# A change to a kernel

A Trainium2 kernel in raw Bass. Each change is traced through the code before it is run; then its result is given, and at the end why.

## The inputs

The reference program's inputs, by name, type and shape:

~~~text
x: float32 [4, 256, 256]
ctx_512: float32 [4, 256, 64]
g_xattn: float32 [1]
g_ffn: float32 [1]
L0_xattn_W0: float32 [8, 64, 32]
L0_xattn_a_self0: float32 [8, 32]
L0_xattn_a_neigh0: float32 [8, 32]
L0_xattn_b0: float32 [8, 32]
L0_xattn_W1: float32 [8, 256, 32]
L0_xattn_a_self1: float32 [8, 32]
L0_xattn_a_neigh1: float32 [8, 32]
L0_xattn_b1: float32 [8, 32]
L0_ffn_w_router: float32 [8, 256]
L0_ffn_wg: float32 [8, 640, 256]
L0_ffn_wu: float32 [8, 640, 256]
L0_ffn_wd: float32 [8, 256, 640]
L0_ffn_sg: float32 [2, 640, 256]
L0_ffn_su: float32 [2, 640, 256]
L0_ffn_sd: float32 [2, 256, 640]
~~~

## The kernel

This version passes the check below. Parts that the changes do not touch are left out, as marked.

~~~python
from contextlib import ExitStack
import concourse.bass as bass
from concourse import mybir
F32 = mybir.dt.float32
BF16 = mybir.dt.bfloat16
U32 = mybir.dt.uint32
I32 = mybir.dt.int32
ALU = mybir.AluOpType
ACT = mybir.ActivationFunctionType
AX = mybir.AxisListType
P = 128
B, N, D = 4, 256, 256
F_IN = 64
HEADS, FO = 8, 32
E, NSH, I = 8, 2, 640
T = B * N
HV = N // P
TT = T // P
KC = D // P
IC = I // P
TOPK = 2
SLOT_TILES = TOPK * TT + E - 1
REGION = T + P
REGIONS = E + 1
ROW = D + 8
W_COL, ID_COL = D, D + 1
QUAD = 4
UNITS = HV * HEADS // QUAD
LAYERS = 2
LEAK = 0.2
MASK = 1e10
EPS = 1e-5
BIG = 3.0e38
GU = 2 * I
W_EXP = KC * GU + IC * D
GATE_CHUNKS = ((0, 256), (256, 256), (512, 128))
PARTS = 3
SIDES = 2
PART_ROWS = 32 * PARTS
RAMPS = 12
PIECES = NSH * IC
DOWNS = ((0, 0), (0, 1), (1, 0), (1, 1))
SLOTS_IN = 6
PEELED = 4
ROUTED_LOOPS = (SLOT_TILES - 1 - PEELED) // SLOTS_IN
N_PARAMS = 2 * LAYERS * D + LAYERS * D + 2
ORDER = ((0, 0), (1, 0), (0, 1), (2, 0), (1, 1), (3, 0), (2, 1), (3, 1))
TIGHT = tuple(L for L in range(1, len(ORDER) - 1) if ORDER[L + 1] == (ORDER[L - 1][0], 1))
STREAM = len(ORDER)
ALL_UNITS = STREAM * UNITS
PAIR = 2
FILL_UNITS = 2 * UNITS
FILL_AT = tuple(UNITS * (ORDER.index((n, 1)) + 2) for n in range(PAIR))
ROUTE_AT = (22, 28)
AHEAD = 3
def layers_before(L, layer):
    return sum(1 for n, l in ORDER[:max(L, 0)] if l == layer)
def fill_pieces(w):
    for n, at in enumerate(FILL_AT):
        if at <= w < at + FILL_UNITS:
            return n, (2 * (w - at), 2 * (w - at) + 1)
    return None, ()
def gate_col(i):
    c0, cw = GATE_CHUNKS[i * P // 256]
    return 2 * c0 + i * P - c0, 2 * c0 + cw + i * P - c0
def build(nc, x, ctx_t, w0, w1, params, w_router, w_experts, slots, out):
    with ExitStack() as stack:
        def sb(name, shape, dt=F32):
            return stack.enter_context(nc.sbuf_tensor(name, shape, dt))[(slice(None),) * len(shape)]
        def bank(name, shape, dt=F32):
            return stack.enter_context(nc.psum_tensor(name, shape, dt))[(slice(None),) * len(shape)]
        def sem(name):
            return stack.enter_context(nc.semaphore(name))
        weights = sb("weights", [P, (E + NSH) * W_EXP])
        rows = [[sb(f"rows{c}{k}", [P, HV, ROW]) for k in range(TOPK)] for c in range(PAIR)]
        x_norm_t = [sb(f"x_norm_t{c}", [P, KC, N]) for c in range(PAIR)]
        att_exp = sb("att_exp", [P, HV, D])
        ident = sb("ident", [P, P])
        router_w = sb("router_w", [P, KC, E])
        tanh_gates = sb("tanh_gates", [P, 2])
        hidden = sb("hidden", [P, NSH * IC * N])
        hid_shared = hidden.rearrange("p (e i n) -> p e i n", e=NSH, i=IC)
        hid = hidden[:, 0:2 * I].rearrange("p (s i) -> p s i", s=2)
        hid_t = hidden[:, 2 * I:4 * I].rearrange("p (s i n) -> p s i n", s=2, i=IC)
        gate_tanh = sb("gate_tanh", [P, 3, N])
        gate_silu = sb("gate_silu", [P, 3, N])
        y_sb = sb("y_sb", [P, HV, D])
        tile_in = sb("tile_in", [P, SLOTS_IN, ROW])
        tile_t = sb("tile_t", [P, 2, KC, P])
        w1_sb = sb("w1_sb", [P, KC, D])
        wa_sb = sb("wa_sb", [P, 1 + KC, PART_ROWS])
        LATE = 4
        scratch_at = [(E - LATE) * W_EXP]
        def carve(shape, dt=F32):
            n = 1
            for s in shape[1:]:
                n *= s
            n = n if dt == F32 else (n + 1) // 2
            a = scratch_at[0]
            scratch_at[0] = a + n
            assert scratch_at[0] <= E * W_EXP
            v = weights[:, a:a + n]
            if dt != F32:
                v = v.bitcast(dt)
            if len(shape) == 3:
                v = v.rearrange("p (a b) -> p a b", a=shape[1])
            return v
        x_in = [carve([P, HV, D]) if n < PAIR else sb(f"x_in{n}", [P, HV, D]) for n in range(B)]
        spare_in = tile_in.rearrange("p s r -> p (s r)")
        spare_t = tile_t.rearrange("p s k n -> p (s k n)")
        mask = [carve([P, HV, D]) for n in range(PAIR)] + [
            spare_in[:, n * HV * D:(n + 1) * HV * D].rearrange("p (h d) -> p h d", h=HV) for n in range(B - PAIR)]
        ctx_sb = [carve([P, N]) for c in range(PAIR)]
        w0_sb = carve([P, D])
        params_sb = carve([P, N_PARAMS])
        pick_self = carve([P, HEADS, N], BF16)
        pick_neigh = carve([P, HEADS, P], BF16)
        feat = [carve([P, HV, D]) for c in range(PAIR)]
        parts_t = [carve([P, N], BF16) for c in range(PAIR)]
        rest = carve([P, N])
        logits = carve([P, AHEAD, QUAD * N])
        probs_t = carve([P, 2, QUAD * HV * P])
        neg_max = carve([P, AHEAD, QUAD])
        sums = carve([P, PAIR, HV * HEADS])
        o_inv = carve([P, HV * HEADS])
        stats = [carve([P, HV, 8]) for c in range(PAIR)]
        att = carve([P, HV, D])
        elu = [carve([P, HV, D]) for c in range(PAIR)]
        h0_t = [carve([P, KC, N]) for n in range(PAIR)] + [
            v.rearrange("p (k n) -> p k n", k=KC) for v in (spare_in[:, 2 * HV * D:3 * HV * D], spare_t)]
        wa_prod = att_exp
        a_of = params_sb[:, 0:2 * LAYERS * D].rearrange("p (l s h f) -> p l s h f", l=LAYERS, s=SIDES, h=HEADS)
        bias_of = params_sb[:, 2 * LAYERS * D:3 * LAYERS * D].rearrange("p (l d) -> p l d", l=LAYERS)
        gates = params_sb[:, 3 * LAYERS * D:3 * LAYERS * D + 2]
        ps_z = bank("ps_z", [P, 2, 512])
        ps_pt = bank("ps_pt", [P, QUAD * HV * P])
        ps_y = ps_pt.rearrange("p (h c d) -> p h c d", h=HV, c=PAIR)
        ps_f = bank("ps_f", [P, 512])
        ps_t = bank("ps_t", [P, 512])
        ps_o = bank("ps_o", [P, 512])
        ps_gu = bank("ps_gu", [P, 512])
        ps_chunk = (ps_gu, ps_z[:, 0, :], ps_z[:, 1, :])
        ld_w, ld_w1, ld_params = sem("ld_w"), sem("ld_w1"), sem("ld_params")
        ld_x = [sem(f"ld_x{n}") for n in range(B)]
        ld_ctx = [sem(f"ld_ctx{c}") for c in range(PAIR)]
        ld_shared = sem("ld_shared")
        ld_expert = [sem(f"ld_expert{e}") for e in range(E)]
        const_step, ident_ready = sem("const_step"), sem("ident_ready")
        pick8_ready, pick_ready, ramp_ready = sem("pick8_ready"), sem("pick_ready"), sem("ramp_ready")
        gates_ready, wa_step, wa_ready = sem("gates_ready"), sem("wa_step"), sem("wa_ready")
        dstep, bn_ready, var_ready, inv_ready, mask_ready = sem("dstep"), sem("bn_ready"), sem("var_ready"), sem("inv_ready"), sem("mask_ready")
        pool_passed = sem("pool_passed")
        node_scores, feat_ready, feat_copied, parts_ready = sem("node_scores"), sem("feat_ready"), sem("feat_copied"), sem("parts_ready")
        z_ready, z_copied, bent_ready, max_ready = sem("z_ready"), sem("z_copied"), sem("bent_ready"), sem("max_ready")
        probs_ready, probs_turned = sem("probs_ready"), sem("probs_turned")
        probs_copied = sem("probs_copied")
        o_ready, o_read, att_ready, exp_ready = sem("o_ready"), sem("o_read"), sem("att_ready"), sem("exp_ready")
        h0_ready, h0_turned, h0_copied = sem("h0_ready"), sem("h0_turned"), sem("h0_copied")
        x_norm_ready, x_norm_turned, x_norm_copied = sem("x_norm_ready"), sem("x_norm_turned"), sem("x_norm_copied")
        rows_copied, router_ready, router_exped = sem("rows_copied"), sem("router_ready"), sem("router_exped")
        both_ready, ranks_ready, sent_ready, st_rows = sem("both_ready"), sem("ranks_ready"), sem("sent_ready"), sem("st_rows")
        gu_ready, tanh_ready, silu_ready, hid_ready = sem("gu_ready"), sem("tanh_ready"), sem("silu_ready"), sem("hid_ready")
        y_ready, y_saved, st_base = sem("y_ready"), sem("y_saved"), sem("st_base")
        fill_step, st_fill, table_ready = sem("fill_step"), sem("st_fill"), sem("table_ready")
        r_gu, r_tanh, r_silu, r_hid = sem("r_gu"), sem("r_tanh"), sem("r_silu"), sem("r_hid")
        r_ht, r_htc, r_y, r_ysb = sem("r_ht"), sem("r_htc"), sem("r_y"), sem("r_ysb")
        r_ld = [sem(f"r_ld{i}") for i in range(SLOTS_IN)]
        r_xt, r_xtc, r_add = sem("r_xt"), sem("r_xtc"), sem("r_add")
        w_exp = weights.rearrange("p (e w) -> p e w", e=E + NSH)
        router_exp = sb("router_exp", [P, HV, E])
        score_r = sb("score_r", [P, HV, E])
        sel = sb("sel", [P, TOPK, HV * E])
        both_bf = sb("both_bf", [P, HV * E], BF16)
        tmp_r = sb("tmp_r", [P, HV * E])
        best = sb("best", [P, TOPK, HV])
        top_r = sb("top_r", [P, HV])
        before = sb("before", [P, HV * E])
        next_row = sb("next_row", [P, E])
        pos_f = sb("pos_f", [P, TOPK, HV])
        pos = sb("pos", [P, PAIR, TOPK, HV], U32)
        token_id = sb("token_id", [P, HV])
        fill_r = sb("fill_r", [P, E])
        tiles_r = sb("tiles_r", [P, 3, E])
        cmp_r = sb("cmp_r", [P, SLOT_TILES * E])
        start_r = sb("start_r", [P, SLOT_TILES])
        expert_f = sb("expert_f", [P, SLOT_TILES])
        expert_i = sb("expert_i", [P, SLOT_TILES], I32)
        row_i = sb("row_i", [P, SLOT_TILES], I32)
        ramp_pri = sb("ramp_pri", [P, E])
        ramp_region = sb("ramp_region", [P, E])
        ramp_128 = sb("ramp_128", [P, TT])
        ramp_tile = sb("ramp_tile", [P, SLOT_TILES])
        pick8 = sb("pick8", [P, SIDES, HEADS])
        below = sb("below", [P, P], BF16)
        ones_bf = sb("ones_bf", [P, P], BF16)
        minus_half = sb("minus_half", [P, HV])
        pad_row = sb("pad_row", [P, ROW])
        zero_row = sb("zero_row", [P, D])
        block = stack.enter_context(nc.Block())
        @block.sync
        def _(sp):
            def load_ctx(n):
                sp.dma_start(ctx_sb[n % PAIR][0:F_IN, :], ctx_t[n]).then_inc(ld_ctx[n % PAIR], 16)
            def load_x(n):
                sp.dma_start(x_in[n], x[n * N:(n + 1) * N, :].rearrange("(h p) d -> p h d", p=P)).then_inc(ld_x[n], 16)
            sp.dma_start(params_sb, params.rearrange("(o d) -> o d", o=1).to_broadcast([P, N_PARAMS])).then_inc(ld_params, 16)
            for n in range(PAIR):
                load_ctx(n)
                load_x(n)
            for n in range(PAIR, B):
                load_x(n)
            for n in range(PAIR, B):
                sp.wait_ge(feat_ready, n - PAIR + 1)
                load_ctx(n)
            sp.dma_start(w_exp[:, E:E + NSH, :], w_experts[E:E + NSH].rearrange("e p w -> p e w")).then_inc(ld_shared, 16)
            sp.wait_ge(fill_step, 3)
            fill = pad_row.rearrange("p (o r) -> p o r", o=1).to_broadcast([P, REGION // P, ROW])
            for e in range(REGIONS):
                sp.dma_start(slots[e * REGION:(e + 1) * REGION, :].rearrange("(k p) r -> p k r", p=P), fill).then_inc(st_fill, 16)
            sp.dma_start(out[T:T + P, :], zero_row).then_inc(st_fill, 16)
            for e in range(E - LATE):
                sp.dma_start(w_exp[:, e, :], w_experts[e]).then_inc(ld_expert[e], 16)
            sp.wait_ge(x_norm_ready, HV * B)
            for e in range(E - LATE, E):
                sp.dma_start(w_exp[:, e, :], w_experts[e]).then_inc(ld_expert[e], 16)
            sp.wait_ge(st_rows, 16 * TOPK * TT)
            sp.wait_ge(table_ready, 1)
            def load_tile(j, slot):
                row = sp.value_load(row_i[0:1, bass.ds(j, 1)], min_val=0, max_val=REGION * REGIONS - P)
                sp.dma_start(tile_in[:, slot, :], slots[bass.ds(row, P), :]).then_inc(r_ld[slot], 16)
            for j in range(SLOTS_IN):
                load_tile(j, j)
            FULL = SLOT_TILES // SLOTS_IN - 1
            with sp.Fori(1, 1 + FULL) as q:
                for s in range(SLOTS_IN):
                    j = SLOTS_IN * q + s
                    sp.wait_ge(r_add, 16 * (j - SLOTS_IN + 1))
                    load_tile(j, s)
            for j in range(SLOTS_IN * (1 + FULL), SLOT_TILES):
                sp.wait_ge(r_add, 16 * (j - SLOTS_IN + 1))
                load_tile(j, j % SLOTS_IN)
            sp.wait_ge(r_add, 16 * SLOT_TILES)
        @block.gpsimd
        def _(pool):
            pool.memset(ident, 0.0).then_inc(const_step, 1)
            pool.memset(pick8, 0.0).then_inc(const_step, 1)
            pool.memset(wa_sb, 0.0).then_inc(const_step, 1)
            pool.memset(minus_half, -0.5).then_inc(const_step, 1)
            pool.wait_ge(const_step, 4)
            pool.affine_select(out=ident, in_=ident, compare_op=ALU.not_equal, fill=1.0, base=0,
                               pattern=[[-1, P]], channel_multiplier=1).then_inc(ident_ready, 1)
            for part in range(PARTS):
                if part > 0:
                    pool.wait_ge(pick8_ready, SIDES * part)
# ... lines 255 to 276 left out
            def power(nth, c):
                pool.wait_ge(var_ready, nth + 1)
                pool.tensor_tensor(stats[c][:, :, 7:8], stats[c][:, :, 7:8], minus_half.rearrange("p (a o) -> p a o", o=1),
                                   ALU.pow).then_inc(inv_ready, 1)
            def copy_rows(n, c):
                pool.wait_ge(x_norm_ready, HV * n + HV)
                pool.sem_inc(pool_passed, 1)
                pool.tensor_copy(rows[c][1][:, :, 0:D], rows[c][0][:, :, 0:D]).then_inc(rows_copied, 1)
            def send_rows(n, c):
                pool.wait_ge(sent_ready, n + 1)
                pool.sem_inc(pool_passed, 1)
                for k in range(TOPK):
                    for half in range(HV):
                        pool.indirect_dma_start(
                            out=slots, out_offset=bass.IndirectOffsetOnAxis(ap=pos[:, c, k, half:half + 1], axis=0),
                            in_=rows[c][k][:, half, :], in_offset=None).then_inc(st_rows, 16)
# ... lines 293 to 303 left out
            def add_tile(j, slot, y_slot):
                pool.wait_ge(r_ysb, j + 1)
                pool.sem_inc(pool_passed, 1)
                pool.indirect_dma_start(
                    out=out, out_offset=bass.IndirectOffsetOnAxis(ap=tile_in[:, slot, ID_COL:ID_COL + 1].bitcast(U32), axis=0),
                    in_=y_sb[:, y_slot, :], in_offset=None, compute_op=ALU.add).then_inc(r_add, 16)
                pool.wait_ge(r_add, 16 * (j + 1))
# ... lines 311 to 316 left out
        def _(pe):
# ... lines 318 to 357 left out
            def turn(w):
                pe.wait_ge(probs_ready, w + 1)
                if w > 0:
                    pe.wait_ge(probs_copied, w)
                for i in range(QUAD * HV):
                    mm = pe.transpose(ps_pt[:, i * P:(i + 1) * P], logits[:, w % AHEAD, i * P:(i + 1) * P], ident)
                mm.then_inc(probs_turned, 1)
# ... lines 365 to 381 left out
            def turn_rows(src, done):
                for half in range(HV):
                    for k in range(KC):
                        mm = pe.transpose(ps_t[:, (k * HV + half) * P:(k * HV + half + 1) * P],
                                          src[:, half, k * P:(k + 1) * P], ident)
                mm.then_inc(done, 1)
            def turn_h0(n):
                pe.wait_ge(h0_ready, n + 1)
                turn_rows(elu[ORDER.index((n, 0)) % PAIR], h0_turned)
            def turn_x_norm(n):
                pe.wait_ge(x_norm_ready, HV * (n + 1))
                turn_rows(rows[n % PAIR][0], x_norm_turned)
            def router(n):
                pe.wait_ge(x_norm_copied, n + 1)
                if n > 0:
                    pe.wait_ge(router_exped, n)
                for half in range(HV):
                    for k in range(KC):
                        mm = pe.matmul(ps_f[:, half * E:(half + 1) * E], x_norm_t[n % PAIR][:, k, half * P:(half + 1) * P],
                                       router_w[:, k, :], start=(k == 0), stop=(k == KC - 1))
                mm.then_inc(router_ready, 1)
            def ranks(n, dst):
                pe.wait_ge(both_ready, n + 1)
                first, second = both_bf[:, 0:E], both_bf[:, E:2 * E]
                pe.matmul(dst[:, 0:E], below, first, start=True, stop=True)
                pe.matmul(dst[:, E:2 * E], below, second, start=True, stop=False)
                pe.matmul(dst[:, E:2 * E], ones_bf, first, start=False, stop=True)
                pe.matmul(dst[:, 2 * E:3 * E], ones_bf, first, start=True, stop=False)
                pe.matmul(dst[:, 2 * E:3 * E], ones_bf, second, start=False, stop=True).then_inc(ranks_ready, 1)
            def gate_up(n, i, dst):
                base = (E + i // IC) * W_EXP
                for part, col in enumerate(gate_col(i % IC)):
                    for k in range(KC):
                        a = base + k * GU + col
                        mm = pe.matmul(dst[:, part * N:(part + 1) * N], weights[:, a:a + P],
                                       x_norm_t[n % PAIR][:, k, :], start=(k == 0), stop=(k == KC - 1))
                mm.then_inc(gu_ready, 1)
            def down(n, half, e, dst):
                for i in range(IC):
                    a = (E + e) * W_EXP + KC * GU + i * D
                    mm = pe.matmul(dst, hid_shared[:, e, i, half * P:(half + 1) * P], weights[:, a:a + D],
                                   start=(e == 0 and i == 0), stop=(e == NSH - 1 and i == IC - 1))
                if half == HV - 1 and e == NSH - 1:
                    mm.then_inc(y_ready, 1)
# ... lines 426 to 447 left out
            for w in range(ALL_UNITS):
# ... lines 449 to 453 left out
                after_tight = L in TIGHT and u == 3
                if w in ROUTE_AT:
                    pe.wait_ge(feat_copied, min(L + 2, STREAM))
                    router(filled)
# ... lines 458 to 481 left out
                if tight:
                    scores(w + 2)
                if w - 1 in ROUTE_AT:
                    ranks(filled, ps_f)
            for n in range(PAIR, B):
# ... lines 487 to 517 left out
            def turn_in(q, r):
                j = SLOTS_IN * q + r
                pe.wait_ge(r_ld[r % SLOTS_IN], 16 * (q + r // SLOTS_IN + 1))
                if not isinstance(j, int) or j >= 1:
                    pe.wait_ge(r_xtc, j)
                for k in range(KC):
                    mm = pe.transpose(ps_t[:, k * P:(k + 1) * P], tile_in[:, r % SLOTS_IN, k * P:(k + 1) * P], ident)
                mm.then_inc(r_xt, 1)
            def gate_chunk(q, r, c, off):
                j = SLOTS_IN * q + r
                c0, cw = GATE_CHUNKS[c]
                if c == 0:
                    pe.wait_ge(r_xtc, j + 1)
                if not isinstance(j, int) or j >= 1:
                    pe.wait_ge(r_hid, 3 * j + c - 2)
                for k in range(KC):
                    mm = pe.matmul(ps_chunk[c][:, 0:2 * cw], tile_t[:, r % 2, k, :],
                                   weights[:, bass.ds(off + (k * GU + 2 * c0), 2 * cw)],
                                   start=(k == 0), stop=(k == KC - 1))
                mm.then_inc(r_gu, 1)
            def expert_at(q, r):
                e = pe.value_load(expert_i[0:1, bass.ds(SLOTS_IN * q + r, 1)], min_val=0, max_val=E - 1)
                return e * W_EXP
            def turn_hidden(q, r):
                j = SLOTS_IN * q + r
                pe.wait_ge(r_hid, 3 * j + 3)
                if not isinstance(j, int) or j >= 1:
                    pe.wait_ge(r_htc, j)
                for i in range(IC):
                    mm = pe.transpose(ps_pt[:, i * P:(i + 1) * P], hid[:, r % 2, i * P:(i + 1) * P], ident)
                mm.then_inc(r_ht, 1)
            def down_tile(q, r):
                j = SLOTS_IN * q + r
                off = expert_at(q, r)
                pe.wait_ge(r_htc, j + 1)
                if not isinstance(j, int) or j >= 1:
                    pe.wait_ge(r_ysb, j)
                for i in range(IC):
                    mm = pe.matmul(ps_o[:, 0:D], hid_t[:, r % 2, i, :],
                                   weights[:, bass.ds(off + (KC * GU + i * D), D)], start=(i == 0), stop=(i == IC - 1))
                mm.then_inc(r_y, 1)
# ... lines 559 to 584 left out
        def _(act):
# ... lines 586 to 595 left out
            def copy_features(L):
                act.wait_ge(feat_ready, L + 1)
                if L >= PAIR:
                    act.wait_ge(o_ready, L - PAIR + 1)
                act.activation(feat[L % PAIR].rearrange("p a d -> p (a d)"), ps_f, ACT.Copy).then_inc(feat_copied, 1)
            def copy_scores(w):
                act.wait_ge(z_ready, w + 1)
                act.activation(logits[:, w % AHEAD, :], ps_z.rearrange("p a n -> p (a n)"), ACT.Copy).then_inc(z_copied, 1)
            def exponent(w):
                L, u = w // UNITS, w % UNITS
                act.wait_ge(max_ready, w + 1)
                for i in range(QUAD):
                    v = logits[:, w % AHEAD, i * N:(i + 1) * N]
                    s = u * QUAD + i
                    ins = act.activation(v, v, ACT.Exp, bias=neg_max[:, w % AHEAD, i:i + 1], scale=-1.0,
                                         accum_out=sums[:, L % PAIR, s:s + 1])
                ins.then_inc(probs_ready, 1)
            def copy_turned(w):
                act.wait_ge(probs_turned, w + 1)
                act.activation(probs_t[:, w % 2, :], ps_pt, ACT.Copy).then_inc(probs_copied, 1)
            def elu_exponent(L):
                act.wait_ge(att_ready, L + 1)
                act.activation(att_exp, att, ACT.Exp).then_inc(exp_ready, 1)
            def copy_h0(n):
                act.wait_ge(h0_turned, n + 1)
                act.activation(h0_t[n].rearrange("p k n -> p (k n)"), ps_t, ACT.Copy).then_inc(h0_copied, 1)
            def copy_x_norm(n):
                act.wait_ge(x_norm_turned, n + 1)
                act.activation(x_norm_t[n % PAIR].rearrange("p k n -> p (k n)"), ps_t, ACT.Copy).then_inc(x_norm_copied, 1)
            def router_exponent(n):
                act.wait_ge(router_ready, n + 1)
                if n > 0:
                    act.wait_ge(both_ready, n)
                act.activation(router_exp, ps_f[:, 0:HV * E].rearrange("p (a e) -> p a e", a=HV), ACT.Exp, scale=-1.0).then_inc(router_exped, 1)
            def tanh_piece(n, i, s):
                act.wait_ge(gu_ready, PIECES * n + i + 1)
                act.activation(gate_tanh[:, s, :], ps_chunk[s][:, 0:N], ACT.Tanh, scale=0.5).then_inc(tanh_ready, 1)
            def store_base(n):
                act.wait_ge(y_saved, n + 1)
                act.dma_start(out[n * N:(n + 1) * N, :].rearrange("(h p) d -> p h d", p=P), y_sb).then_inc(st_base, 16)
# ... lines 636 to 640 left out
            for w in range(ALL_UNITS):
                L, u = w // UNITS, w % UNITS
                filled, pieces = fill_pieces(w)
                tight = L in TIGHT and u == 2
                if w in ROUTE_AT:
                    router_exponent(filled)
                if w + 2 < ALL_UNITS and not tight:
# ... lines 648 to 685 left out
            def copy_in(q, r):
                act.wait_ge(r_xt, SLOTS_IN * q + r + 1)
                act.activation(tile_t[:, r % 2, :, :].rearrange("p a b -> p (a b)"), ps_t[:, 0:D], ACT.Copy).then_inc(r_xtc, 1)
# ... lines 689 to 710 left out
        def _(dve):
            count = [0]
            def link(ins):
                count[0] += 1
                ins.then_inc(dstep, 1)
                dve.wait_ge(dstep, count[0])
# ... lines 717 to 737 left out
            def normalise(src, c, nth):
                for half in range(HV):
                    dve.bn_stats(stats[c][:, half, 0:6], src[:, half, :]).then_inc(bn_ready, 1)
                dve.wait_ge(bn_ready, HV * (nth + 1))
                for half in range(HV):
                    ins = dve.bn_aggr(stats[c][:, half, 6:8], stats[c][:, half, 0:6])
                link(ins)
                dve.tensor_scalar(stats[c][:, :, 7:8], stats[c][:, :, 7:8], EPS, None, ALU.add).then_inc(var_ready, 1)
                dve.wait_ge(inv_ready, nth + 1)
            def make_mask(n):
                c = n % PAIR
                dve.wait_ge(ld_x[n], 16)
                normalise(x_in[n], c, n)
                for half in range(HV):
                    ins = dve.tensor_scalar(mask[n][:, half, :], x_in[n][:, half, :], stats[c][:, half, 6:7], stats[c][:, half, 7:8],
                                            ALU.subtract, ALU.mult)
                link(ins)
                dve.tensor_scalar(mask[n], mask[n], 1.0, MASK, ALU.subtract, ALU.mult).then_inc(mask_ready, 1)
            def split_scores(L):
                dve.wait_ge(node_scores, L + 1)
                v, z = parts_t[L % PAIR], ps_t[0:PART_ROWS, 0:N]
                link(dve.tensor_copy(v[0:PART_ROWS, :], z))
                link(dve.tensor_tensor(rest[0:PART_ROWS, :], z, v[0:PART_ROWS, :], ALU.subtract))
                link(dve.tensor_copy(v[0:64, :], rest[0:64, :]))
                dve.tensor_tensor(v[0:32, :], rest[0:32, :], v[0:32, :], ALU.subtract).then_inc(parts_ready, 1)
# ... lines 763 to 776 left out
            def divide(L):
                c = L % PAIR
                dve.wait_ge(o_ready, L + 1)
                link(dve.reciprocal(o_inv, sums[:, c, :]))
                dve.tensor_tensor(att.rearrange("p a (h f) -> p (a h) f", h=HEADS), ps_o.rearrange("p (h f) -> p h f", f=FO),
                                  o_inv.rearrange("p (h o) -> p h o", o=1).to_broadcast([P, HV * HEADS, FO]), ALU.mult
                                  ).then_inc(o_read, 1)
                dve.wait_ge(o_read, L + 1)
                dve.tensor_tensor(att, att, bias_of[:, ORDER[L][1], :].rearrange("p (o d) -> p o d", o=1).to_broadcast([P, HV, D]),
                                  ALU.add).then_inc(att_ready, 1)
                dve.wait_ge(att_ready, L + 1)
                link(dve.tensor_scalar(elu[c], att, 0.0, -1.0, ALU.max, ALU.add))
            def end_elu(L):
                c = L % PAIR
                dve.wait_ge(exp_ready, L + 1)
                ins = dve.scalar_tensor_tensor(out=elu[c], in0=att_exp, scalar=1.0, in1=elu[c], op0=ALU.min, op1=ALU.add)
                if ORDER[L][1] == 0:
                    ins.then_inc(h0_ready, 1)
                else:
                    link(ins)
            def after_attention(n):
                c = n % PAIR
                link(dve.scalar_tensor_tensor(out=x_in[n], in0=elu[ORDER.index((n, 1)) % PAIR], scalar=tanh_gates[:, 0:1], in1=x_in[n],
                                              op0=ALU.mult, op1=ALU.add))
                normalise(x_in[n], c, B + n)
                if n >= PAIR:
                    dve.wait_ge(st_rows, 16 * TOPK * HV * (n - PAIR + 1))
                for half in range(HV):
                    dve.tensor_scalar(rows[c][0][:, half, 0:D], x_in[n][:, half, :], stats[c][:, half, 6:7], stats[c][:, half, 7:8],
                                      ALU.subtract, ALU.mult).then_inc(x_norm_ready, 1)
            def silu_up(n, ready_tanh, ready_silu, ready_hid, s, w, gate, up, dst):
                dve.wait_ge(ready_tanh, n + 1)
                dve.scalar_tensor_tensor(out=gate_silu[:, s, 0:w], in0=gate_tanh[:, s, 0:w], scalar=1.0, in1=gate,
                                         op0=ALU.add, op1=ALU.mult).then_inc(ready_silu, 1)
                dve.wait_ge(ready_silu, n + 1)
                dve.scalar_tensor_tensor(out=dst, in0=gate_silu[:, s, 0:w], scalar=0.5, in1=up,
                                         op0=ALU.mult, op1=ALU.mult).then_inc(ready_hid, 1)
            def shared_piece(n, i, s):
                silu_up(PIECES * n + i, tanh_ready, silu_ready, hid_ready, s, N, ps_chunk[s][:, 0:N],
                        ps_chunk[s][:, N:2 * N], hid_shared[:, i // IC, i % IC, :])
            def save_base(n, src):
                dve.wait_ge(y_ready, n + 1)
                if n > 0:
                    dve.wait_ge(st_base, 16 * n)
                dve.scalar_tensor_tensor(out=y_sb, in0=src, scalar=tanh_gates[:, 1:2], in1=x_in[n],
                                         op0=ALU.mult, op1=ALU.add).then_inc(y_saved, 1)
            def over_experts(ap):
                return ap.rearrange("p (t o) -> p t o", o=1).to_broadcast([P, HV, E])
            def over_tiles(ap, n=HV):
                return ap.rearrange("p (o e) -> p o e", o=1).to_broadcast([P, n, E])
            def te(ap):
                return ap.rearrange("p (t e) -> p t e", e=E)
# ... lines 829 to 888 left out
            for w in range(ALL_UNITS):
# ... lines 890 to 915 left out
                if w == UNITS * 2 + 1:
                    make_mask(2)
                if w in ROUTE_AT:
                    choose(filled)
                if w - 1 in ROUTE_AT:
                    place(filled, ps_f)
                if w - (FILL_UNITS - 1) in FILL_AT:
# ... lines 923 to 939 left out
            def hidden_chunk(q, r, c):
                c0, cw = GATE_CHUNKS[c]
                silu_up(3 * (SLOTS_IN * q + r) + c, r_tanh, r_silu, r_hid, c, cw, ps_chunk[c][:, 0:cw],
                        ps_chunk[c][:, cw:2 * cw], hid[:, r % 2, c0:c0 + cw])
            def scale_output(q, r):
                j = SLOTS_IN * q + r
                dve.wait_ge(r_y, j + 1)
                if not isinstance(j, int) or j >= 2:
                    dve.wait_ge(r_add, 16 * (j - 1))
                dve.tensor_scalar(y_sb[:, r % 2, :], ps_o[:, 0:D], tile_in[:, r % SLOTS_IN, W_COL:W_COL + 1], None, ALU.mult
                                  ).then_inc(r_ysb, 1)
            def step(q, r):
                s = SLOTS_IN * q + r
                inner = not isinstance(s, int)
                if inner or s < SLOT_TILES:
                    hidden_chunk(q, r, 0)
                if inner or s >= 2:
                    scale_output(q, r - 2)
                if inner or s < SLOT_TILES:
                    hidden_chunk(q, r, 1)
                    hidden_chunk(q, r, 2)
# ... lines 961 to 967 left out
def kernel(x, ctx_512, g_xattn, g_ffn, L0_xattn_W0, L0_xattn_a_self0, L0_xattn_a_neigh0, L0_xattn_b0,
# ... lines 969 to 974 left out
    def expert_rows(gate, up, down):
        n = gate.shape[0]
        g = np.asarray(gate).transpose(0, 2, 1).reshape(n, KC, P, I)
        u = np.asarray(up).transpose(0, 2, 1).reshape(n, KC, P, I)
        cols = []
        for c0, cw in GATE_CHUNKS:
            cols += [g[..., c0:c0 + cw], u[..., c0:c0 + cw]]
        gu = np.concatenate(cols, -1).transpose(0, 2, 1, 3).reshape(n, P, KC * GU)
        d = np.asarray(down).transpose(0, 2, 1).reshape(n, IC, P, D).transpose(0, 2, 1, 3).reshape(n, P, IC * D)
        return np.concatenate([gu, d], -1)
# ... lines 985 to 998 left out
    args = {n: nc.dram_tensor(n, a.shape, mybir.dt.from_np(a.dtype), kind="ExternalInput").ap()
            for n, a in arrays.items()}
    args["slots"] = nc.dram_tensor("slots", (REGIONS * REGION, ROW), mybir.dt.float32, kind="Internal").ap()
    args["out"] = nc.dram_tensor("out", (T + P, D), mybir.dt.float32, kind="ExternalOutput").ap()
# ... lines 1003 to 1006 left out
~~~

## The check

Each version is built for the chip and then run in the instruction-level simulator with its race detector on. The run must end, and the outputs must be finite and agree with the reference within bounds. A version can fail by a data race, a semaphore race, a deadlock, NaN or inf, wrong values, a read of memory that it has not written, or a refusal by the build. The simulator fills memory that was never written with NaN and refuses most reads of bytes that still belong to an earlier tile.

## Change 1, to the kernel above

~~~diff
--- before.py
+++ after.py
@@ -51,7 +51,7 @@
 PAIR = 2
 FILL_UNITS = 2 * UNITS
 FILL_AT = tuple(UNITS * (ORDER.index((n, 1)) + 2) for n in range(PAIR))
-ROUTE_AT = (22, 28)
+ROUTE_AT = (22, 25)
 AHEAD = 3
 def layers_before(L, layer):
     return sum(1 for n, l in ORDER[:max(L, 0)] if l == layer)
~~~

### Trace

1. The diff has one hunk: `ROUTE_AT = (22, 28)` becomes `(22, 25)`. It moves every site testing `w in ROUTE_AT` or `w - 1 in ROUTE_AT`: `router` and `ranks` on PE, `router_exponent` on ACT, `choose` and `place` on DVE. Touched are, among others, bank `ps_f`, the semaphores `feat_copied`, `router_ready`, `router_exped`, `both_ready` and `ranks_ready`, and the routing buffers. No shape changes.

2. Constants. `UNITS = HV * HEADS // QUAD` = 2·8/4 = 4, and `ALL_UNITS` = 32. `FILL_AT` = (4·(2+2), 4·(4+2)) = (16, 24), with `FILL_UNITS` = 8. `fill_pieces` gives n=0 for w=16..23 and n=1 for w=24..31. Does w=25 still select sequence 1? Yes, `filled` = 1 at 25 and also at 26, where `ranks` and `place` now run. No `None` reaches them.

3. First routing, w=22: L=5, u=2, unchanged. `pe.wait_ge(feat_copied, min(L + 2, STREAM))` waits for 7, so for layer entries 0..6. Entry 6 is `(2, 1)`; its input is h0 of sequence 2, produced by entry 3, which finished long before.

4. Second routing, old place w=28: L=7, wait min(9, 8) = 8. New place w=25: L=6, u=1, wait min(8, 8) = 8. The threshold stays 8, but it is asked for three units earlier. Can `feat_copied` be 8 by then? The eighth increment is `copy_features(7)` on ACT, after `act.wait_ge(feat_ready, L + 1)` = 8, which PE signals for entry 7's feature matmuls. Those must stand before the router in PE's stream.

5. What does entry 7 need? `ORDER[7]` = (3, 1), whose input is `h0_t[3]` from entry 5, `ORDER[5]` = (3, 0). Entry 5 owns w=20..23. Its chain after the last unit is: `turn(23)` after `probs_ready` 24, `copy_turned`, weighing, `o_ready` 6, `divide(5)`, `elu_exponent(5)`, `end_elu(5)` raising `h0_ready`, `turn_h0(3)`, `copy_h0(3)`, and only then the features of entry 7.

6. `TIGHT` by hand: L=1 (ORDER[2] = (0,1), ORDER[0][0] = 0) and L=6 (ORDER[7] = (3,1), ORDER[5][0] = 3). So entry 6 is a layer whose successor consumes the immediately preceding entry. At w=26 (L=6, u=2) `tight` is true, and PE defers `scores(w + 2)`, that is `scores(28)`, the first unit of entry 7, to the end of the iteration. ACT excludes the same unit at the top with `and not tight`. That deferral serves a feature step for entry 7 falling late, around w=25 or w=26.

7. The lines that issue the features inside the PE loop (449 to 453, 458 to 481) are left out. Does any printed line place them before the router of w=25? None does. `if w in ROUTE_AT:` stands near the top of the PE body, and `scores(28)` is the only printed reason to hold back. For `feat_ready` 8 to precede the router, the entire chain of step 5 would have to be closed within w=24, one unit after entry 5's last; then the deferral to the end of w=26 would serve little.

8. If the features stand in w=25 after the router, or in w=26, PE blocks at `feat_copied >= 8` with count 7. ACT at w=25 enters `router_exponent(1)` and waits `router_ready >= 2`, which only the blocked router raises. PE cannot reach the feature matmuls because its instructions are taken in order. No other engine increments `feat_copied`. That is a cycle, on every schedule.

9. Remaining places. `router(1)` also waits `x_norm_copied >= 2`; sequence 1 comes from entry 4, and its expert pieces begin at w=24, so that data is wanted at that time anyway. `router_exped >= 1` and `both_ready >= 1` come from sequence 0, routed at w=22 and 23. `ranks(1, ps_f)` waits `both_ready >= 2` at w=26. Would `ps_f` be overwritten under entry 7's features? The wait for 8 guards exactly that bank, so a race on it is excluded by the same wait that blocks. `pos[:, c]` uses c=1, distinct from sequence 0.

10. Weighing: the one serious finding is the wait for the eighth feature copy, placed before the tight layer can supply it. A pass would require the unseen features to be issued in w=24, which the tight handling speaks against. The forecast is that PE stops at w=25 in the router, with ACT and then DVE waiting behind it: a deadlock.

Verdict before the run: it deadlocks (chance of passing: 12 in 100).

### Result

The version deadlocked.

~~~text
DeadlockException: Deadlock detected!
simulate(): machine quiescent with 18 timeline(s) still parked — deadlock:
  core 0 I-1495: parked on SemWait { wait: SyncWait { sync_type: semaphore, id: 134, ant_name: Some("feat_copied"), wait_mode: sem_ge_imm, wait_value: Some(8), wait_reg: None }, receive_overhead_ns: 12 }
  core 0 I-3634: parked on SemWait { wait: SyncWait { sync_type: semaphore, id: 154, ant_name: Some("router_ready"), wait_mode: sem_ge_imm, wait_value: Some(2), wait_reg: None }, receive_overhead_ns: 4 }
  core 0 I-4481: parked on SemWait { wait: SyncWait { sync_type: semaphore, id: 146, ant_name: Some("exp_ready"), wait_mode: sem_ge_imm, wait_value: Some(6), wait_reg: None }, receive_overhead_ns: 7 }
  core 0 I-483: parked on SemWait { wait: SyncWait { sync_type: semaphore, id: 128, ant_name: Some("var_ready"), wait_mode: sem_ge_imm, wait_value: Some(7), wait_reg: None }, receive_overhead_ns: 35 }
[cut]
~~~

## Trying a fix

Step 8 found it: the message parks `feat_copied` at 8 (router at w=25) and `router_ready` at 2 (`router_exponent(1)`); `exp_ready` at 6 shows `end_elu(5)` still open. The message is cut. With the wait for 8 kept, a repair must route after entry 7's features; w=27 likely does, still before 28.

~~~diff
--- before.py
+++ after.py
@@ -52,5 +52,5 @@
 FILL_UNITS = 2 * UNITS
 FILL_AT = tuple(UNITS * (ORDER.index((n, 1)) + 2) for n in range(PAIR))
-ROUTE_AT = (22, 25)
+ROUTE_AT = (22, 27)
 AHEAD = 3
 def layers_before(L, layer):
~~~

At w=27 the deferred `scores(28)` of w=26 is behind, and entry 7's features and their copy likely are too, so the wait for 8 can end while `ps_f` stays guarded. `fill_pieces` still gives sequence 1 at 27 and 28. The risk is that `after_tight` in left-out lines holds the features back until u=3, behind the router; the same deadlock would then return. That risk is real but the smaller one. Chance of passing: 62 in 100.

The patched version passed the check.

The pass confirms that in the simulator unit 27 is late enough for the wait for 8 and that `ranks` and `place` fit in unit 28; the patched version was not run on a chip. It cures the fault by order, with every wait kept. It gives up two of the three units that the change gained, and unit 26 was not tried. Where entry 7's features stand was guessed from left-out lines; the pass shows only that they are supplied in time.

## Why change 1 failed

The deciding rule comes from the code: in an in-order stream, a semaphore wait must not stand ahead of work that the semaphore's count depends on, on its own engine or through another. Before the change, unit 28 put the second routing in L = 7, behind all units of the tight entry 6. A chip would hang too (not run): the Trainium skill, in Debugging Trainium Hangs, names unsatisfiable semaphore waits as a cause.

The trace in hindsight. The forecast was right. Steps 4 and 8 decided it, and they hold: the wait for 8 at unit 25, then the ACT exponent blocked behind PE. Steps 6 and 7 rested on left-out lines for where entry 7's features are issued, and the "on every schedule" of step 8 inherits that. The result settles the doubt for unit 25: entry 5's ELU was unfinished, so entry 7's features could not have been formed from it. Step 8 left out one link, that ACT's block also holds `elu_exponent(5)`, which step 5 had listed in the chain: ACT, which takes its instructions in order and alone raises `exp_ready`, is parked at `router_ready` 2 while DVE still waits for `exp_ready` 6. The pass of the patched version shows that the features and their copy do not depend on anything behind the routing of unit 27; it does not show in which unit they stand.

To carry over. When a constant moves a step to an earlier unit of a software pipeline, recompute each wait threshold there and trace the producer of that count through every engine, checking that none of its links is queued behind the moved step or its partners on the other engines.
